# A change to a kernel

A Trainium2 kernel in raw Bass. Each change is traced through the code before it is run; then its result is given, and at the end why.

## The inputs

The reference program's inputs, by name, type and shape:

~~~text
L0_attn_u: float32 [2, 2048, 128]
L0_attn_in_proj_w: float32 [642, 128]
L0_attn_conv_w: float32 [384, 1, 4]
L0_attn_conv_b: float32 [384]
L0_attn_dt_bias: float32 [2]
L0_attn_A_log: float32 [2]
L0_attn_D_param: float32 [2]
L0_attn_norm_w: float32 [256]
L0_attn_out_proj_w: float32 [128, 256]
L0_ffn_gate_w: float32 [8, 128]
L0_ffn_w1: float32 [8, 341, 128]
L0_ffn_w2: float32 [8, 341, 128]
L0_ffn_w3: float32 [8, 128, 341]
~~~

## The kernel

This version passes the check below. Parts that the changes do not touch are left out, as marked.

~~~python
from contextlib import ExitStack
import concourse.bass as bass
from concourse import mybir
F32 = mybir.dt.float32
U32 = mybir.dt.uint32
I32 = mybir.dt.int32
ALU = mybir.AluOpType
ACT = mybir.ActivationFunctionType
AX = mybir.AxisListType
P = 128
LN_EPS = 1e-5
RMS_EPS = 1e-5
DECAY_FLOOR = -104.0
TOP_K = 2
OOB = 65535
def rolled(eng, n, head, tail, unroll, body, done=0):
    first = -(-head // unroll)
    last = (n - tail) // unroll
    for s in range(done, first * unroll):
        body(s // unroll, s % unroll)
    with eng.Fori(first, last, 1) as g:
        for u in range(unroll):
            body(g, u)
    for s in range(last * unroll, n):
        body(s // unroll, s % unroll)
def fixed(i):
    return isinstance(i, int)
def from_(i, k):
    return not fixed(i) or i >= k
def before(i, n):
    return not fixed(i) or i < n
def build(nc, u, in_projT, conv_w, conv_b, dt_bias, A_log, D_param, norm_w, out_projT, gateT, w1T, w2T, w3T, out):
    BATCH, SEQ, D = u.shape
    N = BATCH * SEQ
    TILES = N // P
    Q = 4
    KC = Q // BATCH
    QUADS = TILES // Q
    E, HID = w1T.shape[1], w1T.shape[2]
    DI = norm_w.shape[0] * norm_w.shape[1]
    HEADS = dt_bias.shape[0]
    CONV = conv_b.shape[0] * conv_b.shape[1]
    TAPS = conv_w.shape[2]
    DS = (CONV - DI) // 2
    CT = CONV // P
    HALO = TAPS - 1
    W = Q * P
    SL_ = KC * P
    NL = E + HEADS
    HC = -(-HID // P)
    BLOCKS = (N * TOP_K) // P + E
    ROW = D + 2
    XD = 4
    CD = 4
    R8 = 8
    assert D == P and HEADS == 2 and DI == HEADS * P and DS == 64 and BLOCKS % R8 == 0 and CT == 3
    with ExitStack() as ctx:
        def sb(name, shape, dt=F32):
            return ctx.enter_context(nc.sbuf_tensor(name, shape, dt))
        def sem(name):
            return ctx.enter_context(nc.semaphore(name))
        def sems(name, n):
            return [sem(f"{name}{k}") for k in range(n)]
        sorted_rows = nc.dram_tensor("sorted_rows", [BLOCKS * P, ROW], F32, kind="Internal").ap()
        slot_rows = nc.dram_tensor("slot_rows", [N * TOP_K, D], F32, kind="Internal").ap()
        ecum_rows = nc.dram_tensor("ecum_rows", [TILES * HEADS, P], F32, kind="Internal").ap()
        ident = sb("ident", [P, P])
        upper = sb("upper", [P, P])
        after = sb("after", [P, P])
# ... lines 70 to 77 left out
        w_in = sb("w_in", [P, 2 * DI + 2 * DS + HEADS])
# ... lines 79 to 84 left out
        d_skip = sb("d_skip", [P, HEADS])
        w_norm = sb("w_norm", [P, HEADS])
        w_out = sb("w_out", [P, HEADS, D])
        w12 = sb("w12", [P, E * 2 * HID])
        w3 = sb("w3", [P, E * HC * D])
        w3v = w3[:, :].rearrange("p (e k c) -> p e k c", e=E, k=HC)
        acc = sb("acc", [P, TILES, D])
        xnT = sb("xnT", [P, TILES * P])
        rows = sb("rows", [P, TOP_K, TILES, ROW])
        dest = sb("dest", [P, TOP_K, TILES], U32)
        dt_all = sb("dt_all", [P, TILES, HEADS])
        a_all = sb("a_all", [P, TILES, HEADS])
        w_end = sb("w_end", [P, TILES, HEADS])
        e_tot = sb("e_tot", [P, TILES])
        expert_off = sb("expert_off", [1, 2, BLOCKS], I32)
        state = [[sb(f"state{b}{k}", [P, P]) for k in range(2)] for b in range(BATCH)]
        WORK = 24 * 1024 + 512
        work = sb("work", [P, WORK])
        used = [0]
        def carve(shape, dt=F32):
            n = 1
            for s in shape:
                n *= s
            a = work[:, used[0]:used[0] + n]
            used[0] += n
            assert used[0] <= WORK, used[0]
            if dt is not F32:
                a = a.bitcast(dt)
            if len(shape) == 1:
                return a
            names = "abcd"[:len(shape)]
            return a.rearrange(f"p ({' '.join(names)}) -> p {' '.join(names)}",
                               **{names[k]: shape[k] for k in range(1, len(shape))})
# ... lines 118 to 128 left out
        xn = [carve([Q, D]) for _ in range(2)]
        xnTs = [carve([W]) for _ in range(2)]
# ... lines 131 to 136 left out
        FILL = 8
        fill = carve([FILL, ROW])
        lg = carve([TILES, NL])
        V = [carve([TILES, E]) for _ in range(4)]
        VT = [carve([E, TILES]) for _ in range(5)]
# ... lines 142 to 145 left out
        be = carve([BLOCKS, E])
        bn = carve([BLOCKS])
        sp_ = [carve([TILES, HEADS]) for _ in range(10)]
        minus1 = carve([TILES, HEADS])
        ecum = carve([TILES, HEADS])
        ecT = carve([P])
        used[0] = split
# ... lines 153 to 162 left out
        xg = [carve([P]) for _ in range(2)]
# ... lines 164 to 169 left out
        bank = [ctx.enter_context(nc.psum_tensor(f"bank{k}", [P, 512], F32)) for k in range(8)]
        wts_route = sem("router_weights_in")
        wts = sem("weights_in")
        wts_moe = sem("expert_weights_in")
# ... lines 174 to 179 left out
        w3_zero = sem("w3_zeroed")
        x_in = sems("x_in", XD)
        a_stats, a_mv, a_ve, a_rstd, a_nb, a_norm, a_row, a_tr, a_cpT, a_cpTs, a_lg = (
            sem(n) for n in ("ln_stats", "ln_mean_var", "ln_ve", "ln_rstd", "ln_bias", "ln_normed", "ln_rows",
                             "ln_transposed", "xnT_ready", "xnTs_ready", "logits_ready"))
        v_link = sem("vector_step")
        g_link = sem("gpsimd_step")
# ... lines 187 to 192 left out
        r_off = sem("expert_offsets_ready")
        r_abs = sem("dt_abs_ready")
        r_exp = sem("dt_exp_ready")
        r_na = sem("exp_a_log_ready")
        r_a = sem("decays_ready")
        r_cum = sem("cumulated_ready")
        r_ecum = sem("ecum_ready")
# ... lines 200 to 205 left out
        p_pre, p_z, p_T, p_G, p_D, p_st, p_y, p_O = (
            sem(n) for n in ("conv_in_projected", "z_projected", "x_transposed", "bc_product", "decay_sums",
                             "state_added", "y_ready", "out_projected"))
        s_pre, s_z, s_xs, s_ed, s_sq = (sem(n) for n in ("pre_copied", "z_silued", "conv_silued", "decays_exped",
                                                         "squares_ready"))
        v_halo, v_tap, v_conv, v_xdt, v_bw, v_gT, v_mT, v_S, v_ye, v_yg, v_ms, v_out = (
            sem(n) for n in ("halo_copied", "tap_added", "conv_ready", "xdt_ready", "bw_ready", "gT_ready",
                             "mT_ready", "state_ready", "y_skip_added", "y_gated", "mean_square_ready",
                             "mamba_added"))
# ... lines 215 to 218 left out
        m_pad = sem("pad_zeroed")
# ... lines 220 to 228 left out
        def tiles_view(dram):
            return dram.rearrange("b (i k p) d -> i p b k d", k=KC, p=P)
# ... lines 231 to 234 left out
        def quad(t, i):
            return t[:, bass.ds(Q * i, Q)]
        def take_over_b(eng):
            eng.wait_ge(a_row, TOP_K * QUADS)
            eng.wait_ge(f_out, 16 * BLOCKS // FILL)
            eng.wait_ge(r_ecD, 16)
            eng.wait_ge(r_off, 1)
        @block.sync
        def _(sp):
            def load_x(g, w):
                i = XD * g + w
                if from_(i, XD):
                    sp.wait_ge(a_stats, i - XD + 1)
                for b in range(BATCH):
                    sp.dma_start(acc[:, bass.ds(Q * i + KC * b, KC), :],
                                 u_v[i][:, b]).then_inc(x_in[w], 16)
                if fixed(i) and i == 1:
                    small_weights()
            def small_weights():
                sp.dma_start(w_small[:, 0:E], gateT).then_inc(wts_route, 16)
                sp.dma_start(w_small[:, E:NL], in_projT[:, 2 * DI + 2 * DS:]).then_inc(wts_route, 16)
                sp.dma_start(b_dt[:, :], dt_bias.partition_broadcast(P)).then_inc(wts, 16)
                sp.dma_start(a_log[:, :], A_log.partition_broadcast(P)).then_inc(wts, 16)
                sp.dma_start(d_skip[:, :], D_param.partition_broadcast(P)).then_inc(wts, 16)
                sp.dma_start(w_norm[:, :], norm_w).then_inc(wts, 16)
                sp.dma_start(b_conv[:, :], conv_b).then_inc(wts, 16)
                sp.dma_start(w_conv[:, :, :], conv_w).then_inc(wts, 16)
                sp.dma_start(w_out[:, :, :], out_projT.rearrange("(h p) d -> p h d", p=P)).then_inc(wts, 16)
                sp.dma_start(w_in[:, :], in_projT).then_inc(wts, 16)
            rolled(sp, QUADS, XD, 0, XD, load_x)
            sp.wait_ge(f_set, 1)
            sp.wait_ge(f_meta, 1)
            fv = sorted_rows.rearrange("(p c q) r -> c p (q r)", p=P, q=FILL)
            for c in range(BLOCKS // FILL):
                sp.dma_start(fv[c], fill.rearrange("p q r -> p (q r)")).then_inc(f_out, 16)
            v12 = w12[:, :].rearrange("p (e two h) -> p e two h", e=E, two=2)
            sp.dma_start(v12[:, :, 0, :], w1T).then_inc(wts_moe, 16)
            sp.dma_start(v12[:, :, 1, :], w2T).then_inc(wts_moe, 16)
            sp.wait_ge(w3_zero, 1)
            for k in range(HC):
                m = min(P, HID - k * P)
                sp.dma_start(w3v[0:m, :, k, :], w3T[k * P:k * P + m]).then_inc(wts_moe, 16)
            sp.wait_ge(r_ecS, 1)
            sp.dma_start(ecum_rows, ecT[0:TILES * HEADS, :]).then_inc(r_ecD, 16)
            sp.wait_ge(r_ecD, 16)
# ... lines 280 to 296 left out
            def load_block(g, w):
                if from_(g, 1):
                    sp.wait_ge(m_out[w], 16 * g)
                j = R8 * g + w
                sp.dma_start(xin[w], sorted_v[j]).then_inc(m_in[w], 16)
# ... lines 302 to 304 left out
            def store(g, w):
                i = CD * g + w
                sp.wait_ge(f_res, i + 1)
                for b in range(BATCH):
                    sp.dma_start(out_v[i][:, b], res[w][:, KC * b:KC * b + KC, :]).then_inc(o_out[w], 16)
            def fetch(g, w):
                i = CD * g + w
                if from_(i, CD):
                    sp.wait_ge(f_sum, i - CD + 1)
                for b in range(BATCH):
                    sp.dma_start(ys[w][:, KC * b:KC * b + KC].rearrange("p k s d -> p k (s d)"),
                                 slots_v[i][:, b]).then_inc(y_in[w], 16)
                if from_(i, CD):
                    store(g - 1, w)
# ... lines 319 to 324 left out
        def _(gp):
            def tri(t, pattern, cm, op):
                gp.affine_select(out=t[:, :], in_=t[:, :], compare_op=op, fill=0.0, base=0,
                                 pattern=[[pattern, P]], channel_multiplier=cm).then_inc(c_done, 1)
# ... lines 329 to 353 left out
            def ln(g, w):
                i = 2 * g + w
                if True:
                    gp.wait_ge(a_mv, i + 1)
                    if from_(i, 2):
                        gp.wait_ge(a_norm, i - 1)
                    gp.tensor_tensor(ve[w], mean_var[w][:, :, 1], eps_c[:, :], ALU.add).then_inc(a_ve, 1)
                    gp.tensor_tensor(nmean[w], mean_var[w][:, :, 0], minus_c[:, :], ALU.mult).then_inc(a_ve, 1)
                    gp.wait_ge(a_ve, 2 * i + 2)
                    gp.tensor_tensor(rstd[w], ve[w], neg_half[:, :], ALU.pow).then_inc(a_rstd, 1)
                    gp.wait_ge(a_rstd, i + 1)
                    gp.tensor_tensor(nbias[w], nmean[w], rstd[w], ALU.mult).then_inc(a_nb, 1)
# ... lines 366 to 368 left out
            def link(ins):
                steps[0] += 1
                ins.then_inc(g_link, 1)
                gp.wait_ge(g_link, steps[0])
            def wide2(t):
                return t.unsqueeze(1).to_broadcast([P, TILES, HEADS])
# ... lines 375 to 380 left out
            gp.tensor_tensor(mag, twice, x, ALU.subtract).then_inc(r_abs, 1)
            gp.wait_ge(r_na, 1)
            link(gp.tensor_scalar(neg_a[:, :], neg_a[:, :], -1.0, None, ALU.mult))
            gp.memset(minus1, -1.0).then_inc(g_link, 1)
            steps[0] += 1
            gp.wait_ge(r_exp, 1)
            link(gp.tensor_scalar(den, e, 2.0, None, ALU.add))
            link(gp.tensor_tensor(inv, den, minus1, ALU.pow))
            link(gp.tensor_tensor(s_, e, inv, ALU.mult))
            link(gp.tensor_tensor(s2, s_, s_, ALU.mult))
            link(gp.tensor_scalar(poly, s2, 1.0 / 15, 1.0 / 13, ALU.mult, ALU.add))
# ... lines 392 to 397 left out
            link(gp.tensor_tensor(inv, dt_all[:, :, :], wide2(neg_a[:, :]), ALU.mult))
            gp.tensor_scalar(a_all[:, :, :], inv, DECAY_FLOOR, None, ALU.max).then_inc(r_a, 1)
            def make_aU(i):
                for h in range(HEADS):
                    if i >= 1:
                        gp.wait_ge(p_D, HEADS * i)
                    gp.tensor_tensor(aU[:, h, :].rearrange("p (m t) -> p m t", m=Q),
                                     upper[:, :].unsqueeze(1).to_broadcast([P, Q, P]),
                                     quad(a_all, i)[:, :, h].unsqueeze(2).to_broadcast([P, Q, P]),
                                     ALU.mult).then_inc(g_aU, 1)
            def make_ce(q):
                v = q % 2
                gp.wait_ge(c_in[v], 16 * HEADS * (q // 2 + 1))
                gp.wait_ge(e_in[v], 16 * HEADS * (q // 2 + 1))
                if q >= 1:
                    gp.wait_ge(p_y, KC * q)
                gp.tensor_tensor(ce, cd[v], ebc[v].rearrange("p m t -> p (m t)"), ALU.mult).then_inc(g_ce, 1)
            def scatter(i, m):
                r = Q * i + m
                for s in range(TOP_K):
                    gp.indirect_dma_start(
                        out=sorted_rows, out_offset=bass.IndirectOffsetOnAxis(ap=dest[:, s, r:r + 1], axis=0),
                        in_=rows[:, s, r, :], in_offset=None).then_inc(sc_in, 16)
# ... lines 421 to 437 left out
            def put(g, w):
                gp.wait_ge(m_yo, R8 * g + w + 1)
                gp.wait_ge(m_in[w], 16 * (g + 1))
                gp.indirect_dma_start(
                    out=slot_rows, out_offset=bass.IndirectOffsetOnAxis(ap=xin[w][:, D + 1:D + 2].bitcast(U32), axis=0),
                    in_=yo[w], in_offset=None, bounds_check=bound, oob_is_err=False).then_inc(m_out[w], 16)
# ... lines 444 to 446 left out
        def _(act):
# ... lines 448 to 461 left out
            def evac_pre(g, w):
                i = 2 * g + w
                for c in range(CT):
                    act.wait_ge(p_pre, CT * i + c + 1)
                    if from_(i, 1):
                        act.wait_ge(v_halo, i)
                        act.wait_ge(s_xs, CT * (i - 1) + c + 1)
                    act.activation(pre[w][:, c, :, HALO:],
                                   bank[c % 2][:, :].rearrange("p (b t) -> p b t", b=BATCH), ACT.Copy)
                    act.activation(conv[:, c, :], bank[c % 2][:, :], ACT.Copy,
                                   scale=w_conv[:, c, TAPS - 1:TAPS]).then_inc(s_pre, 1)
            def silu_z(g, w):
                i = 2 * g + w
                for h in range(HEADS):
                    act.wait_ge(p_z, HEADS * i + h + 1)
                    if from_(i, 2):
                        act.wait_ge(v_yg, HEADS * (i - 1))
                    act.activation(zs[w][:, h, :], bank[1 - h][:, :], ACT.Silu).then_inc(s_z, 1)
            def silu_conv(g, w):
                i = 2 * g + w
                for c in range(CT):
                    act.wait_ge(v_conv, CT * i + c + 1)
                    if from_(i, 2):
                        act.wait_ge(p_T, CT * (i - 1))
                        act.wait_ge(p_G, i - 1)
                        act.wait_ge(v_yg, HEADS * (i - 1))
                        act.wait_ge(g_ce, i - 1)
                    act.activation(xT[w][:, c, :] if c < HEADS else bcT[w], conv[:, c, :], ACT.Silu,
                                   bias=b_conv[:, c:c + 1]).then_inc(s_xs, 1)
            act.wait_ge(wts, 128)
            act.activation(neg_a[:, :], a_log[:, :], ACT.Exp).then_inc(r_na, 1)
            evac_pre(0, 0)
            act.wait_ge(r_abs, 1)
            act.activation(sp_[4], sp_[3], ACT.Exp, scale=-1.0).then_inc(r_exp, 1)
            act.wait_ge(r_d, 1)
            act.activation(ex_top, tn[2], ACT.Exp).then_inc(r_ex, 1)
            silu_z(0, 0)
            silu_conv(0, 0)
# ... lines 500 to 509 left out
            def scan(g, w):
                i = 2 * g + w
                q, r = i - 1, i - 2
                if from_(i, 1) and before(i, QUADS + 1):
                    for h in range(HEADS):
                        act.wait_ge(p_D, HEADS * q + h + 1)
                        if from_(i, 2):
                            act.wait_ge(v_mT, HEADS * (q - 1) + h + 1)
                        act.activation(ed[h], bank[4 if h == 0 else 7][:, :], ACT.Exp).then_inc(s_ed, 1)
                if before(i, QUADS):
                    evac_pre(g, w)
                if from_(i, 2):
                    for h in range(HEADS):
                        act.wait_ge(v_yg, HEADS * r + h + 1)
                        if from_(i, 3):
                            act.wait_ge(p_O, r)
                        act.activation(sq[:, h, :], yg[:, h, :], ACT.Square).then_inc(s_sq, 1)
                if before(i, QUADS):
                    silu_z(g, w)
                    silu_conv(g, w)
            take_over_b(act)
            rolled(act, QUADS + 2, 4, 2, 2, scan, done=1)
            def evac_rows(i, w):
                v = w % 2
                act.wait_ge(m_T, i + 1)
                if from_(i, 2):
                    act.wait_ge(m_h2, i - 1)
                act.activation(xg[v], bank[5 + v][:, 0:P], ACT.Copy).then_inc(m_xg, 1)
            evac_rows(0, 0)
            def moe(g, w):
                j = R8 * g + w
                v = w % 2
                if before(j, BLOCKS):
                    act.wait_ge(m_h1, j + 1)
                    if from_(j, 2):
                        act.wait_ge(m_a, j - 1)
                    act.activation(s1[v][:, 0:HID], bank[v][:, 0:HID], ACT.Silu).then_inc(m_s, 1)
                if before(j + 1, BLOCKS):
                    evac_rows(j + 1, w + 1)
                if from_(j, 2):
                    o = (w - 2) % R8
                    act.wait_ge(m_o, j - 1)
                    if from_(j, R8 + 2):
                        act.wait_ge(m_out[o], 16 * (g if w >= 2 else g - 1))
                    act.activation(yo[o], bank[7][:, 0:D], ACT.Copy).then_inc(m_yo, 1)
            rolled(act, BLOCKS + 2, R8 + 2, 3, R8, moe)
        @block.vector
        def _(ve_):
            link_n = [0]
            def link(ins):
                link_n[0] += 1
                ins.then_inc(v_link, 1)
                ve_.wait_ge(v_link, link_n[0])
            ve_.memset(fill.rearrange("p q r -> p (q r)"), 0.0).then_inc(f_set, 1)
            ve_.wait_ge(f_set, 1)
            ve_.memset(fill[:, :, D + 1].bitcast(U32), OOB).then_inc(f_meta, 1)
            ve_.memset(w3[:, :], 0.0).then_inc(w3_zero, 1)
            for b in range(BATCH):
                s = ve_.memset(state[b][0][:, :], 0.0)
            s.then_inc(s_zero, 1)
            def ln(g, w4):
# ... lines 571 to 574 left out
                    for m in range(Q):
                        s = ve_.bn_stats(stats[w][:, m, :], acc[:, Q * i + m, :])
                    s.then_inc(a_stats, 1)
                if from_(i, 2):
                    ve_.wait_ge(a_norm, i - 1)
                    ve_.wait_ge(c_done, 11 + TOP_K * BATCH)
                    for s in range(TOP_K):
                        ve_.tensor_copy(quad(rows[:, s], i - 2)[:, :, 0:D], xn[w]).then_inc(a_row, 1)
                    ve_.wait_ge(a_tr, i - 1)
                    if from_(i, 4):
                        ve_.wait_ge(a_lg, i - 3)
                    ve_.wait_ge(a_cpT, i - 1)
                    if before(i, QUADS):
                        ve_.wait_ge(a_nb, i - 1)
                        ve_.wait_ge(a_stats, i + 1)
                    ve_.tensor_copy(xnTs[w], bank[w][:, :]).then_inc(a_cpTs, 1)
                else:
                    ve_.wait_ge(a_stats, i + 1)
                if before(i, QUADS):
                    for m in range(Q):
                        s = ve_.bn_aggr(mean_var[w][:, m, :], stats[w][:, m, :])
                    s.then_inc(a_mv, 1)
            rolled(ve_, QUADS + 2, 4, 2, XD, ln)
            def wide(t, n, width):
                return t.unsqueeze(2).to_broadcast([P, n, width])
            def mid(t, n, width):
                return t.unsqueeze(1).to_broadcast([P, n, width])
            def halo(g, w):
                i, v = 2 * g + w, 1 - w
                ve_.wait_ge(s_pre, CT * i)
                ve_.tensor_copy(pre[w][:, :, :, 0:HALO].rearrange("p s b t -> p (s b) t"),
                                pre[v][:, :, :, SL_:SL_ + HALO].rearrange("p s b t -> p (s b) t")
                                ).then_inc(v_halo, 1)
            def conv_taps(g, w, c):
                i = 2 * g + w
                if c == 0:
                    ve_.wait_ge(v_halo, i + 1)
                o = conv[:, c, :].rearrange("p (b t) -> p b t", b=BATCH)
                for k in range(HALO):
                    if k == 0:
                        ve_.wait_ge(s_pre, CT * i + c + 1)
                    else:
                        ve_.wait_ge(v_tap, (HALO - 1) * (CT * i + c) + k)
                    ve_.scalar_tensor_tensor(out=o, in0=pre[w][:, c, :, k:k + SL_], scalar=w_conv[:, c, k:k + 1],
                                             in1=o, op0=ALU.mult, op1=ALU.add
                                             ).then_inc(v_tap if k < HALO - 1 else v_conv, 1)
# ... lines 621 to 638 left out
            ve_.tensor_tensor(tn[2], tn[1], tn[0], ALU.subtract).then_inc(r_d, 1)
            ve_.tensor_tensor(VT[0], hot[0].rearrange("p r e -> p e r"), hot[1].rearrange("p r e -> p e r"),
                              ALU.add).then_inc(r_mask, 1)
            ve_.wait_ge(wts, 128)
            for c in range(CT):
                conv_taps(0, 0, c)
            ve_.wait_ge(r_ex, 1)
# ... lines 646 to 674 left out
                                   en[4][0:1].unsqueeze(1).to_broadcast([1, BLOCKS, E]), ALU.is_ge))
            link(ve_.tensor_reduce(bn[0:1], be[0:1], AX.X, ALU.add))
            link(ve_.tensor_scalar(bn[0:1], bn[0:1], float(E - 1), None, ALU.min))
            ve_.tensor_scalar(expert_off[:, 0, :], bn[0:1], float(2 * HID), None, ALU.mult)
            ve_.tensor_scalar(expert_off[:, 1, :], bn[0:1], float(HC * D), None, ALU.mult).then_inc(r_off, 1)
            ve_.wait_ge(wts, 128)
            for h in range(HEADS):
                link(ve_.tensor_scalar(w_out[:, h, :], w_out[:, h, :], w_norm[:, h:h + 1], None, ALU.mult))
# ... lines 683 to 701 left out
            def scan(g, w):
# ... lines 703 to 707 left out
                if has_r:
                    for h in range(HEADS):
# ... lines 710 to 713 left out
                        ve_.scalar_tensor_tensor(out=yg[:, h, :], in0=xT[w][:, h, :], scalar=d_skip[:, h:h + 1],
                                                 in1=bank[5 + h][:, :], op0=ALU.mult, op1=ALU.add).then_inc(v_ye, 1)
                    for h in range(HEADS):
                        ve_.wait_ge(v_ye, HEADS * r + h + 1)
                        ve_.wait_ge(s_z, HEADS * r + h + 1)
                        ve_.tensor_tensor(yg[:, h, :], yg[:, h, :], zs[w][:, h, :], ALU.mult).then_inc(v_yg, 1)
                if has_i:
                    halo(g, w)
                    conv_taps(g, w, 0)
                if has_q:
                    for h in range(HEADS):
                        ve_.wait_ge(p_T, CT * q + h + 1)
                        if from_(i, 3):
                            ve_.wait_ge(p_y, KC * (q - 1))
                        ve_.tensor_tensor(xdt[v][:, :, h, :], bank[2 + h][:, :].rearrange("p (m t) -> p m t", m=Q),
                                          quad(dt_all, q)[:, :, h].unsqueeze(2).to_broadcast([P, Q, P]),
                                          ALU.mult).then_inc(v_xdt, 1)
                    ve_.wait_ge(p_T, CT * q + 3)
                    if from_(i, 2):
                        ve_.wait_ge(p_st, q)
                    for h in range(HEADS):
# ... lines 735 to 761 left out
                if has_r:
                    ve_.wait_ge(g_rms, r + 1)
                    for m in range(Q):
                        a = acc[:, Q * r + m, :]
                        o = ve_.scalar_tensor_tensor(out=a, in0=bank[4][:, P * m:P * m + P],
                                                     scalar=rms[w][:, m:m + 1], in1=a, op0=ALU.mult, op1=ALU.add)
                    o.then_inc(v_out, 1)
            take_over_b(ve_)
            rolled(ve_, QUADS + 2, 4, 2, 2, scan, done=1)
            ve_.wait_ge(s_xs, CT * QUADS)
            for v in range(2):
                z = ve_.memset(am[v][:, HID:], 0.0)
            z.then_inc(m_pad, 1)
            def moe(g, w):
                j = R8 * g + w
                v = w % 2
                if from_(j, 1) and before(j, BLOCKS + 1):
                    ve_.wait_ge(m_ta, j)
                    if from_(j, 3):
                        ve_.wait_ge(m_o, j - 2)
                    ve_.tensor_copy(amT[1 - v], bank[4][:, 0:HC * P]).then_inc(m_aT, 1)
                if before(j, BLOCKS):
                    ve_.wait_ge(m_h2, j + 1)
                    ve_.wait_ge(m_s, j + 1)
                    if from_(j, 2):
                        ve_.wait_ge(m_ta, j - 1)
                    ve_.scalar_tensor_tensor(out=am[v][:, 0:HID], in0=bank[2 + v][:, 0:HID],
                                             scalar=xin[w][:, D:D + 1], in1=s1[v][:, 0:HID],
                                             op0=ALU.mult, op1=ALU.mult).then_inc(m_a, 1)
# ... lines 791 to 794 left out
            def combine(g, w):
                i = CD * g + w
                ve_.wait_ge(y_in[w], 16 * BATCH * (g + 1))
                if from_(i, CD):
                    ve_.wait_ge(o_out[w], 16 * BATCH * g)
                ve_.tensor_tensor(res[w], ys[w][:, :, 0, :], ys[w][:, :, 1, :], ALU.add).then_inc(f_sum, 1)
                ve_.wait_ge(f_sum, i + 1)
                ve_.tensor_tensor(res[w], res[w], quad(acc, i), ALU.add).then_inc(f_res, 1)
            rolled(ve_, QUADS, CD, 0, CD, combine)
        @block.tensor
        def _(pe):
            pe.wait_ge(c_done, 11 + TOP_K * BATCH)
            def ln(g, w):
# ... lines 808 to 816 left out
                if before(i, QUADS):
                    pe.wait_ge(a_norm, i + 1)
                    if from_(i, 2):
                        pe.wait_ge(a_cpT, i - 1)
                    for m in range(Q):
                        t = pe.transpose(bank[w][:, P * m:P * m + P], xn[w][:, m, :], ident[:, :])
                    t.then_inc(a_tr, 1)
            rolled(pe, QUADS + 2, 4, 2, 2, ln)
            pe.wait_ge(wts, 128)
            pe.wait_ge(a_cpT, QUADS)
            pe.wait_ge(a_cpTs, QUADS)
            def project_conv(g, w):
                i = 2 * g + w
                for c in range(CT):
                    if c == 0 and from_(i, 1):
                        pe.wait_ge(s_z, HEADS * i)
                    if c == 1 and from_(i, 3):
                        pe.wait_ge(v_ms, i - 2)
                    if c == 2:
                        pe.wait_ge(s_pre, CT * i + 1)
                    pe.matmul(bank[c % 2][:, :], w_in[:, DI + P * c:DI + P * c + P], xnT[:, bass.ds(W * i, W)],
                              start=True, stop=True).then_inc(p_pre, 1)
            def project_z(g, w):
                i = 2 * g + w
                for h in range(HEADS):
                    pe.wait_ge(s_pre, CT * i + 2 + h)
                    pe.matmul(bank[1 - h][:, :], w_in[:, P * h:P * h + P], xnT[:, bass.ds(W * i, W)],
                              start=True, stop=True).then_inc(p_z, 1)
            project_conv(0, 0)
            project_z(0, 0)
            pe.wait_ge(r_mask, 1)
            mask = VT[0].rearrange("p e r -> p (e r)")
            pe.matmul(bank[5][:, 0:E * TILES], earlier[:, :], mask, start=True, stop=True)
            pe.matmul(bank[6][:, 0:E * TILES], ones[:, :], mask, start=True, stop=True).then_inc(r_cnt, 1)
            pe.wait_ge(r_a, 1)
            C2 = TILES * HEADS
# ... lines 853 to 861 left out
            def scan(g, w):
# ... lines 863 to 865 left out
                if has_q:
                    for h in range(HEADS):
                        pe.wait_ge(g_aU, HEADS * q + h + 1)
                        if from_(i, 3) and h == 0:
                            pe.wait_ge(v_out, r)
                        if from_(i, 2) and h == 1:
                            pe.wait_ge(v_S, KC * q)
                        pe.matmul(bank[4 if h == 0 else 7][:, :], after[:, :], aU[:, h, :],
                                  start=True, stop=True).then_inc(p_D, 1)
                if before(i, QUADS):
                    project_conv(g, w)
                if has_q:
                    for h in range(HEADS):
                        pe.wait_ge(s_xs, CT * q + h + 1)
                        if from_(i, 2):
                            pe.wait_ge(v_bw if h == 0 else v_gT, q)
                        for m in range(Q):
                            t = pe.transpose(bank[2 + h][:, P * m:P * m + P], xT[v][:, h, P * m:P * m + P], ident[:, :])
                        t.then_inc(p_T, 1)
                    pe.wait_ge(s_xs, CT * q + 3)
                    pe.wait_ge(v_xdt, HEADS * q + 1)
                    for m in range(Q):
                        t = pe.transpose(bank[2][:, P * m:P * m + P], bcT[v][:, P * m:P * m + P], ident[:, :])
# ... lines 889 to 892 left out
                        t = pe.matmul(bank[3][:, P * m:P * m + P], bcT[v][0:DS, P * m:P * m + P],
                                      cd[v][0:DS, P * m:P * m + P], start=True, stop=True)
                    t.then_inc(p_G, 1)
                if before(i, QUADS):
                    project_z(g, w)
                if from_(i, 2):
                    pe.wait_ge(v_yg, HEADS * (r + 1))
# ... lines 900 to 902 left out
                    if before(i, QUADS):
                        pe.wait_ge(s_z, HEADS * i + 1)
                    for m in range(Q):
                        for h in range(HEADS):
# ... lines 907 to 937 left out
                                t = pe.matmul(o, state[b][k][DS * h:DS * h + DS, :],
                                              ce[DS * h:DS * h + DS, P * m:P * m + P], start=False, stop=True)
                        t.then_inc(p_y, 1)
            rolled(pe, QUADS + 2, 4, 2, 2, scan, done=1)
            pe.wait_ge(wts_moe, 16 * (2 + HC))
            pe.wait_ge(r_off, 1)
            pe.wait_ge(m_pad, 1)
            pe.wait_ge(v_ye, HEADS * QUADS)
            pe.wait_ge(v_S, KC * QUADS)
            def turn_rows(g, w):
                j = R8 * g + w
                v = w % 2
                pe.wait_ge(m_in[w], 16 * (g + 1))
                if from_(j, 2):
                    pe.wait_ge(m_xg, j - 1)
                pe.transpose(bank[5 + v][:, 0:P], xin[w][:, 0:D], ident[:, :]).then_inc(m_T, 1)
            turn_rows(0, 0)
            def moe(g, w):
                j = R8 * g + w
                v = w % 2
                if before(j, BLOCKS):
                    off = pe.value_load(expert_off[0:1, 0, bass.ds(j, 1)], min_val=0, max_val=(E - 1) * 2 * HID)
                    pe.wait_ge(m_xg, j + 1)
                    if from_(j, 2):
                        pe.wait_ge(m_s, j - 1)
                    elif j == 1:
                        pe.wait_ge(v_ms, QUADS)
                        pe.wait_ge(v_out, QUADS)
                    pe.matmul(bank[v][:, 0:HID], xg[v], w12[:, bass.ds(off, HID)], start=True, stop=True
                              ).then_inc(m_h1, 1)
                    if from_(j, 2):
                        pe.wait_ge(m_a, j - 1)
                    pe.matmul(bank[2 + v][:, 0:HID], xg[v], w12[:, bass.ds(off + HID, HID)], start=True, stop=True
                              ).then_inc(m_h2, 1)
                if before(j + 1, BLOCKS):
                    turn_rows(g if w < R8 - 1 else g + 1, (w + 1) % R8)
                if from_(j, 1) and before(j, BLOCKS + 1):
                    pe.wait_ge(m_a, j)
                    if from_(j, 2):
                        pe.wait_ge(m_aT, j - 1)
                    for k in range(HC):
                        t = pe.transpose(bank[4][:, P * k:P * k + P], am[1 - v][:, P * k:P * k + P], ident[:, :])
                    t.then_inc(m_ta, 1)
                if from_(j, 2):
                    off3 = pe.value_load(expert_off[0:1, 1, bass.ds(j - 2, 1)], min_val=0, max_val=(E - 1) * HC * D)
                    pe.wait_ge(m_aT, j - 1)
                    if from_(j, 3):
                        pe.wait_ge(m_yo, j - 2)
                    for k in range(HC):
                        t = pe.matmul(bank[7][:, 0:D], amT[v][:, P * k:P * k + P],
                                      w3[:, bass.ds(off3 + D * k, D)], start=(k == 0), stop=(k == HC - 1))
                    t.then_inc(m_o, 1)
            rolled(pe, BLOCKS + 2, 3, 3, R8, moe)
def kernel(**inputs):
    import numpy as np
    import concourse.bacc as bacc
    from concourse.bass_utils import run_bass_kernel_spmd
    a = {k: np.asarray(v) for k, v in inputs.items()}
    conv_w = a["L0_attn_conv_w"]
    laid = {
        "u": a["L0_attn_u"],
        "in_projT": a["L0_attn_in_proj_w"].T,
        "conv_w": conv_w.reshape(-1, 128, conv_w.shape[2]).transpose(1, 0, 2),
        "conv_b": a["L0_attn_conv_b"].reshape(-1, 128).T,
        "dt_bias": a["L0_attn_dt_bias"],
        "A_log": a["L0_attn_A_log"],
        "D_param": a["L0_attn_D_param"],
        "norm_w": a["L0_attn_norm_w"].reshape(-1, 128).T,
        "out_projT": a["L0_attn_out_proj_w"].T,
        "gateT": a["L0_ffn_gate_w"].T,
        "w1T": a["L0_ffn_w1"].transpose(2, 0, 1),
        "w2T": a["L0_ffn_w2"].transpose(2, 0, 1),
        "w3T": a["L0_ffn_w3"].transpose(2, 0, 1),
    }
    nc = bacc.Bacc("TRN2", target_bir_lowering=False, num_devices=1)
    arrays, args = {}, []
    for name, x in laid.items():
        x = np.ascontiguousarray(x)
        arrays["in_" + name] = x
        args.append(nc.dram_tensor("in_" + name, x.shape, mybir.dt.from_np(x.dtype), kind="ExternalInput").ap())
    out = nc.dram_tensor("out_0", laid["u"].shape, F32, kind="ExternalOutput").ap()
    build(nc, *args, out)
    r = run_bass_kernel_spmd(nc, [arrays], core_ids=[0])
    return r.results[0]["out_0"]
~~~

## The check

Each version is built for the chip and then run in the instruction-level simulator with its race detector on. The run must end, and the outputs must be finite and agree with the reference within bounds. A version can fail by a data race, a semaphore race, a deadlock, NaN or inf, wrong values, a read of memory that it has not written, or a refusal by the build. The simulator fills memory that was never written with NaN and refuses most reads of bytes that still belong to an earlier tile.

## Change 1, to the kernel above

~~~diff
--- before.py
+++ after.py
@@ -85,9 +85,9 @@
         d_skip = sb("d_skip", [P, HEADS])
         w_norm = sb("w_norm", [P, HEADS])
         w_out = sb("w_out", [P, HEADS, D])
-        w12 = sb("w12", [P, E * 2 * HID])
-        w3 = sb("w3", [P, E * HC * D])
-        w3v = w3[:, :].rearrange("p (e k c) -> p e k c", e=E, k=HC)
+        EW = 2 * HID + HC * D
+        w_exp = sb("w_exp", [P, E * EW])
+        w_exp_v = w_exp[:, :].rearrange("p (e n) -> p e n", e=E)
         acc = sb("acc", [P, TILES, D])
         xnT = sb("xnT", [P, TILES * P])
         rows = sb("rows", [P, TOP_K, TILES, ROW])
@@ -96,7 +96,7 @@
         a_all = sb("a_all", [P, TILES, HEADS])
         w_end = sb("w_end", [P, TILES, HEADS])
         e_tot = sb("e_tot", [P, TILES])
-        expert_off = sb("expert_off", [1, 2, BLOCKS], I32)
+        expert_off = sb("expert_off", [1, 2 + BLOCKS], I32)
         state = [[sb(f"state{b}{k}", [P, P]) for k in range(2)] for b in range(BATCH)]
         WORK = 24 * 1024 + 512
         work = sb("work", [P, WORK])
@@ -146,7 +146,6 @@
         be = carve([BLOCKS, E])
         bn = carve([BLOCKS])
         sp_ = [carve([TILES, HEADS]) for _ in range(10)]
-        minus1 = carve([TILES, HEADS])
         ecum = carve([TILES, HEADS])
         ecT = carve([P])
         used[0] = split
@@ -193,6 +192,8 @@
         r_off = sem("expert_offsets_ready")
         r_abs = sem("dt_abs_ready")
         r_exp = sem("dt_exp_ready")
+        r_den = sem("series_divisor_ready")
+        r_inv = sem("series_divisor_inverted")
         r_na = sem("exp_a_log_ready")
         r_a = sem("decays_ready")
         r_cum = sem("cumulated_ready")
@@ -267,13 +268,12 @@
             fv = sorted_rows.rearrange("(p c q) r -> c p (q r)", p=P, q=FILL)
             for c in range(BLOCKS // FILL):
                 sp.dma_start(fv[c], fill.rearrange("p q r -> p (q r)")).then_inc(f_out, 16)
-            v12 = w12[:, :].rearrange("p (e two h) -> p e two h", e=E, two=2)
-            sp.dma_start(v12[:, :, 0, :], w1T).then_inc(wts_moe, 16)
-            sp.dma_start(v12[:, :, 1, :], w2T).then_inc(wts_moe, 16)
+            sp.dma_start(w_exp_v[:, :, 0:HID], w1T).then_inc(wts_moe, 16)
+            sp.dma_start(w_exp_v[:, :, HID:2 * HID], w2T).then_inc(wts_moe, 16)
             sp.wait_ge(w3_zero, 1)
             for k in range(HC):
                 m = min(P, HID - k * P)
-                sp.dma_start(w3v[0:m, :, k, :], w3T[k * P:k * P + m]).then_inc(wts_moe, 16)
+                sp.dma_start(w_exp_v[0:m, :, 2 * HID + D * k:2 * HID + D * k + D], w3T[k * P:k * P + m]).then_inc(wts_moe, 16)
             sp.wait_ge(r_ecS, 1)
             sp.dma_start(ecum_rows, ecT[0:TILES * HEADS, :]).then_inc(r_ecD, 16)
             sp.wait_ge(r_ecD, 16)
@@ -381,11 +381,9 @@
             gp.tensor_tensor(mag, twice, x, ALU.subtract).then_inc(r_abs, 1)
             gp.wait_ge(r_na, 1)
             link(gp.tensor_scalar(neg_a[:, :], neg_a[:, :], -1.0, None, ALU.mult))
-            gp.memset(minus1, -1.0).then_inc(g_link, 1)
-            steps[0] += 1
             gp.wait_ge(r_exp, 1)
-            link(gp.tensor_scalar(den, e, 2.0, None, ALU.add))
-            link(gp.tensor_tensor(inv, den, minus1, ALU.pow))
+            gp.tensor_scalar(den, e, 2.0, None, ALU.add).then_inc(r_den, 1)
+            gp.wait_ge(r_inv, 1)
             link(gp.tensor_tensor(s_, e, inv, ALU.mult))
             link(gp.tensor_tensor(s2, s_, s_, ALU.mult))
             link(gp.tensor_scalar(poly, s2, 1.0 / 15, 1.0 / 13, ALU.mult, ALU.add))
@@ -490,9 +488,9 @@
                                    bias=b_conv[:, c:c + 1]).then_inc(s_xs, 1)
             act.wait_ge(wts, 128)
             act.activation(neg_a[:, :], a_log[:, :], ACT.Exp).then_inc(r_na, 1)
-            evac_pre(0, 0)
             act.wait_ge(r_abs, 1)
             act.activation(sp_[4], sp_[3], ACT.Exp, scale=-1.0).then_inc(r_exp, 1)
+            evac_pre(0, 0)
             act.wait_ge(r_d, 1)
             act.activation(ex_top, tn[2], ACT.Exp).then_inc(r_ex, 1)
             silu_z(0, 0)
@@ -528,7 +526,7 @@
                     silu_z(g, w)
                     silu_conv(g, w)
             take_over_b(act)
-            rolled(act, QUADS + 2, 4, 2, 2, scan, done=1)
+            rolled(act, QUADS + 1, 4, 1, 2, scan, done=1)
             def evac_rows(i, w):
                 v = w % 2
                 act.wait_ge(m_T, i + 1)
@@ -536,6 +534,7 @@
                     act.wait_ge(m_h2, i - 1)
                 act.activation(xg[v], bank[5 + v][:, 0:P], ACT.Copy).then_inc(m_xg, 1)
             evac_rows(0, 0)
+            scan(QUADS // 2, 1)
             def moe(g, w):
                 j = R8 * g + w
                 v = w % 2
@@ -563,7 +562,7 @@
             ve_.memset(fill.rearrange("p q r -> p (q r)"), 0.0).then_inc(f_set, 1)
             ve_.wait_ge(f_set, 1)
             ve_.memset(fill[:, :, D + 1].bitcast(U32), OOB).then_inc(f_meta, 1)
-            ve_.memset(w3[:, :], 0.0).then_inc(w3_zero, 1)
+            ve_.memset(w_exp_v[(HID % P) // 32 * 32:, :, EW - D:], 0.0).then_inc(w3_zero, 1)
             for b in range(BATCH):
                 s = ve_.memset(state[b][0][:, :], 0.0)
             s.then_inc(s_zero, 1)
@@ -575,25 +574,28 @@
                     for m in range(Q):
                         s = ve_.bn_stats(stats[w][:, m, :], acc[:, Q * i + m, :])
                     s.then_inc(a_stats, 1)
+                def copy_rows(s):
+                    ve_.tensor_copy(quad(rows[:, s], i - 2)[:, :, 0:D], xn[w]).then_inc(a_row, 1)
                 if from_(i, 2):
                     ve_.wait_ge(a_norm, i - 1)
                     ve_.wait_ge(c_done, 11 + TOP_K * BATCH)
-                    for s in range(TOP_K):
-                        ve_.tensor_copy(quad(rows[:, s], i - 2)[:, :, 0:D], xn[w]).then_inc(a_row, 1)
-                    ve_.wait_ge(a_tr, i - 1)
-                    if from_(i, 4):
-                        ve_.wait_ge(a_lg, i - 3)
-                    ve_.wait_ge(a_cpT, i - 1)
                     if before(i, QUADS):
                         ve_.wait_ge(a_nb, i - 1)
                         ve_.wait_ge(a_stats, i + 1)
-                    ve_.tensor_copy(xnTs[w], bank[w][:, :]).then_inc(a_cpTs, 1)
+                    copy_rows(0)
                 else:
                     ve_.wait_ge(a_stats, i + 1)
                 if before(i, QUADS):
                     for m in range(Q):
                         s = ve_.bn_aggr(mean_var[w][:, m, :], stats[w][:, m, :])
                     s.then_inc(a_mv, 1)
+                if from_(i, 2):
+                    copy_rows(1)
+                    ve_.wait_ge(a_tr, i - 1)
+                    if from_(i, 4):
+                        ve_.wait_ge(a_lg, i - 3)
+                    ve_.wait_ge(a_cpT, i - 1)
+                    ve_.tensor_copy(xnTs[w], bank[w][:, :]).then_inc(a_cpTs, 1)
             rolled(ve_, QUADS + 2, 4, 2, XD, ln)
             def wide(t, n, width):
                 return t.unsqueeze(2).to_broadcast([P, n, width])
@@ -639,6 +641,8 @@
             ve_.tensor_tensor(tn[2], tn[1], tn[0], ALU.subtract).then_inc(r_d, 1)
             ve_.tensor_tensor(VT[0], hot[0].rearrange("p r e -> p e r"), hot[1].rearrange("p r e -> p e r"),
                               ALU.add).then_inc(r_mask, 1)
+            ve_.wait_ge(r_den, 1)
+            ve_.reciprocal(sp_[6], sp_[5]).then_inc(r_inv, 1)
             ve_.wait_ge(wts, 128)
             for c in range(CT):
                 conv_taps(0, 0, c)
@@ -675,8 +679,8 @@
                                    en[4][0:1].unsqueeze(1).to_broadcast([1, BLOCKS, E]), ALU.is_ge))
             link(ve_.tensor_reduce(bn[0:1], be[0:1], AX.X, ALU.add))
             link(ve_.tensor_scalar(bn[0:1], bn[0:1], float(E - 1), None, ALU.min))
-            ve_.tensor_scalar(expert_off[:, 0, :], bn[0:1], float(2 * HID), None, ALU.mult)
-            ve_.tensor_scalar(expert_off[:, 1, :], bn[0:1], float(HC * D), None, ALU.mult).then_inc(r_off, 1)
+            ve_.memset(expert_off[:, 0:2], 0.0)
+            ve_.tensor_scalar(expert_off[:, 2:], bn[0:1], float(EW), None, ALU.mult).then_inc(r_off, 1)
             ve_.wait_ge(wts, 128)
             for h in range(HEADS):
                 link(ve_.tensor_scalar(w_out[:, h, :], w_out[:, h, :], w_norm[:, h:h + 1], None, ALU.mult))
@@ -717,9 +721,6 @@
                         ve_.wait_ge(v_ye, HEADS * r + h + 1)
                         ve_.wait_ge(s_z, HEADS * r + h + 1)
                         ve_.tensor_tensor(yg[:, h, :], yg[:, h, :], zs[w][:, h, :], ALU.mult).then_inc(v_yg, 1)
-                if has_i:
-                    halo(g, w)
-                    conv_taps(g, w, 0)
                 if has_q:
                     for h in range(HEADS):
                         ve_.wait_ge(p_T, CT * q + h + 1)
@@ -728,6 +729,10 @@
                         ve_.tensor_tensor(xdt[v][:, :, h, :], bank[2 + h][:, :].rearrange("p (m t) -> p m t", m=Q),
                                           quad(dt_all, q)[:, :, h].unsqueeze(2).to_broadcast([P, Q, P]),
                                           ALU.mult).then_inc(v_xdt, 1)
+                if has_i:
+                    halo(g, w)
+                    conv_taps(g, w, 0)
+                if has_q:
                     ve_.wait_ge(p_T, CT * q + 3)
                     if from_(i, 2):
                         ve_.wait_ge(p_st, q)
@@ -825,24 +830,24 @@
             pe.wait_ge(wts, 128)
             pe.wait_ge(a_cpT, QUADS)
             pe.wait_ge(a_cpTs, QUADS)
-            def project_conv(g, w):
-                i = 2 * g + w
-                for c in range(CT):
-                    if c == 0 and from_(i, 1):
-                        pe.wait_ge(s_z, HEADS * i)
-                    if c == 1 and from_(i, 3):
-                        pe.wait_ge(v_ms, i - 2)
-                    if c == 2:
-                        pe.wait_ge(s_pre, CT * i + 1)
-                    pe.matmul(bank[c % 2][:, :], w_in[:, DI + P * c:DI + P * c + P], xnT[:, bass.ds(W * i, W)],
-                              start=True, stop=True).then_inc(p_pre, 1)
+            def project_conv(g, w, c):
+                i = 2 * g + w
+                if c == 0 and from_(i, 1):
+                    pe.wait_ge(s_z, HEADS * i)
+                if c == 1 and from_(i, 3):
+                    pe.wait_ge(v_ms, i - 2)
+                if c == 2:
+                    pe.wait_ge(s_pre, CT * i + 1)
+                pe.matmul(bank[c % 2][:, :], w_in[:, DI + P * c:DI + P * c + P], xnT[:, bass.ds(W * i, W)],
+                          start=True, stop=True).then_inc(p_pre, 1)
             def project_z(g, w):
                 i = 2 * g + w
                 for h in range(HEADS):
                     pe.wait_ge(s_pre, CT * i + 2 + h)
                     pe.matmul(bank[1 - h][:, :], w_in[:, P * h:P * h + P], xnT[:, bass.ds(W * i, W)],
                               start=True, stop=True).then_inc(p_z, 1)
-            project_conv(0, 0)
+            for c in range(CT):
+                project_conv(0, 0, c)
             project_z(0, 0)
             pe.wait_ge(r_mask, 1)
             mask = VT[0].rearrange("p e r -> p (e r)")
@@ -872,8 +877,6 @@
                             pe.wait_ge(v_S, KC * q)
                         pe.matmul(bank[4 if h == 0 else 7][:, :], after[:, :], aU[:, h, :],
                                   start=True, stop=True).then_inc(p_D, 1)
-                if before(i, QUADS):
-                    project_conv(g, w)
                 if has_q:
                     for h in range(HEADS):
                         pe.wait_ge(s_xs, CT * q + h + 1)
@@ -882,6 +885,10 @@
                         for m in range(Q):
                             t = pe.transpose(bank[2 + h][:, P * m:P * m + P], xT[v][:, h, P * m:P * m + P], ident[:, :])
                         t.then_inc(p_T, 1)
+                if before(i, QUADS):
+                    project_conv(g, w, 0)
+                    project_conv(g, w, 1)
+                if has_q:
                     pe.wait_ge(s_xs, CT * q + 3)
                     pe.wait_ge(v_xdt, HEADS * q + 1)
                     for m in range(Q):
@@ -893,6 +900,8 @@
                         t = pe.matmul(bank[3][:, P * m:P * m + P], bcT[v][0:DS, P * m:P * m + P],
                                       cd[v][0:DS, P * m:P * m + P], start=True, stop=True)
                     t.then_inc(p_G, 1)
+                if before(i, QUADS):
+                    project_conv(g, w, 2)
                 if before(i, QUADS):
                     project_z(g, w)
                 if from_(i, 2):
@@ -938,7 +947,7 @@
                                 t = pe.matmul(o, state[b][k][DS * h:DS * h + DS, :],
                                               ce[DS * h:DS * h + DS, P * m:P * m + P], start=False, stop=True)
                         t.then_inc(p_y, 1)
-            rolled(pe, QUADS + 2, 4, 2, 2, scan, done=1)
+            rolled(pe, QUADS + 1, 4, 1, 2, scan, done=1)
             pe.wait_ge(wts_moe, 16 * (2 + HC))
             pe.wait_ge(r_off, 1)
             pe.wait_ge(m_pad, 1)
@@ -952,22 +961,28 @@
                     pe.wait_ge(m_xg, j - 1)
                 pe.transpose(bank[5 + v][:, 0:P], xin[w][:, 0:D], ident[:, :]).then_inc(m_T, 1)
             turn_rows(0, 0)
+            offs = []
             def moe(g, w):
                 j = R8 * g + w
                 v = w % 2
+                if w == 0:
+                    n = R8 + 2 if before(j, BLOCKS) else 2
+                    _, offs[:] = nc.values_load_multi_w_load_instructions(
+                        expert_off[0:1, bass.ds(R8 * g, n)], engines=[mybir.EngineType.PE],
+                        min_val=0, max_val=(E - 1) * EW,
+                        skip_runtime_bounds_check_because="VectorE has clamped the expert to 0 .. E - 1")
                 if before(j, BLOCKS):
-                    off = pe.value_load(expert_off[0:1, 0, bass.ds(j, 1)], min_val=0, max_val=(E - 1) * 2 * HID)
+                    off = offs[w + 2]
                     pe.wait_ge(m_xg, j + 1)
                     if from_(j, 2):
                         pe.wait_ge(m_s, j - 1)
                     elif j == 1:
                         pe.wait_ge(v_ms, QUADS)
-                        pe.wait_ge(v_out, QUADS)
-                    pe.matmul(bank[v][:, 0:HID], xg[v], w12[:, bass.ds(off, HID)], start=True, stop=True
+                    pe.matmul(bank[v][:, 0:HID], xg[v], w_exp[:, bass.ds(off, HID)], start=True, stop=True
                               ).then_inc(m_h1, 1)
                     if from_(j, 2):
                         pe.wait_ge(m_a, j - 1)
-                    pe.matmul(bank[2 + v][:, 0:HID], xg[v], w12[:, bass.ds(off + HID, HID)], start=True, stop=True
+                    pe.matmul(bank[2 + v][:, 0:HID], xg[v], w_exp[:, bass.ds(off + HID, HID)], start=True, stop=True
                               ).then_inc(m_h2, 1)
                 if before(j + 1, BLOCKS):
                     turn_rows(g if w < R8 - 1 else g + 1, (w + 1) % R8)
@@ -975,19 +990,23 @@
                     pe.wait_ge(m_a, j)
                     if from_(j, 2):
                         pe.wait_ge(m_aT, j - 1)
+                    else:
+                        pe.wait_ge(v_out, QUADS)
                     for k in range(HC):
                         t = pe.transpose(bank[4][:, P * k:P * k + P], am[1 - v][:, P * k:P * k + P], ident[:, :])
                     t.then_inc(m_ta, 1)
                 if from_(j, 2):
-                    off3 = pe.value_load(expert_off[0:1, 1, bass.ds(j - 2, 1)], min_val=0, max_val=(E - 1) * HC * D)
+                    off = offs[w]
                     pe.wait_ge(m_aT, j - 1)
                     if from_(j, 3):
                         pe.wait_ge(m_yo, j - 2)
                     for k in range(HC):
                         t = pe.matmul(bank[7][:, 0:D], amT[v][:, P * k:P * k + P],
-                                      w3[:, bass.ds(off3 + D * k, D)], start=(k == 0), stop=(k == HC - 1))
+                                      w_exp[:, bass.ds(off + 2 * HID + D * k, D)], start=(k == 0), stop=(k == HC - 1))
                     t.then_inc(m_o, 1)
-            rolled(pe, BLOCKS + 2, 3, 3, R8, moe)
+            moe(0, 0)
+            scan(QUADS // 2, 1)
+            rolled(pe, BLOCKS + 2, 3, 3, R8, moe, done=1)
 def kernel(**inputs):
     import numpy as np
     import concourse.bacc as bacc
~~~

### Trace

1. Hunks in order.
 - `w12` and `w3` merge into `w_exp` [P, E*EW], `EW = 2 * HID + HC * D`, with view `w_exp_v`.
 - `expert_off` becomes [1, 2+BLOCKS].
 - `minus1` goes; semaphores `r_den` and `r_inv` arrive.
 - The sync engine's expert DMAs retarget to slices of `w_exp_v`.
 - GpSimd drops the `minus1` memset and the pow; it waits on `r_inv`.
 - ScalarE does the dt Exp before `evac_pre(0, 0)`. Its scan becomes `rolled(act, QUADS + 1, 4, 1, 2, ...)`, with `scan(QUADS // 2, 1)` after `evac_rows(0, 0)`.
 - - VectorE: a narrower w3 memset, `copy_rows` split in `ln`, a reciprocal, `expert_off` rewritten, halo and `conv_taps(g, w, 0)` moved behind xdt.
 - TensorE: `project_conv` per c and interleaved; scan shortened; batched offset load in `moe`; the `v_out` wait moved to the bank 4 transposes; the last scan placed after `moe(0, 0)`.

2. Does `w_exp` keep its zero padding? The memset covers partitions from `(HID % P) // 32 * 32` up, columns `EW-D:`, the last w3 chunk. Earlier chunks are full, since m = P there. The last chunk's DMA fills 0:m, and the memset starts at or below m. The DMA follows `sp.wait_ge(w3_zero, 1)`. The w1 and w2 DMAs touch columns 0 to 2*HID only, so nothing overlaps them.

3. Do the offsets index correctly? Block b sits at entry b+2. With w == 0 in group g, entries 8g to 8g+9 load; `offs[w + 2]` is block 8g+w and `offs[w]` is block j-2. First trip: `moe(0, 0)` loads entries 0 to 9, with 0 and 1 zeroed by the memset and unused; `offs[w]` is first read at j = 2, where it is entry 2 (block 0). The last full group, g = BLOCKS/8 - 1, reaches entry BLOCKS+1, the final one. At j = BLOCKS, n = 2 gives blocks BLOCKS-2 and BLOCKS-1. The maximum (E-1)*EW matches the clamp. The write carries `r_off`, which TensorE awaits.

4. Can the reciprocal handshake lock? VectorE waits `r_den`; GpSimd raises it after `r_exp`; ScalarE raises that after `r_abs`, no longer behind `evac_pre`. Of other engines' semaphores, GpSimd waits only `r_na` in the printed lines between. `den` is written before `r_den` and `inv` before `r_inv`. That `sp_[5]` and `sp_[6]` are `den` and `inv` lies in lines left out. The removed memset took its `g_link` increment and its `steps[0] += 1` together, so the count stays consistent.

5. `copy_rows` in `ln`: both copies read `xn[w]` after `a_norm`; copy 1 merely moves behind the aggregation. `a_row` still gains TOP_K per quad. The `a_nb` wait still precedes `bn_aggr`. TensorE's wait for ScalarE's read of its transpose bank is on `a_cpT`, outside this hunk.

6. Scan reordering in the middle, i = 3, q = 2. TensorE now transposes x into banks 2 and 3 (p_T), then conv c = 0 and 1, then the bc transpose after `v_xdt` 2q+1, then c = 2. VectorE makes xdt first, needing p_T alone, then halo and `conv_taps(g, w, 0)`. c = 2 waits `s_pre` CT*i+1, raised by ScalarE after p_pre c = 0 and `v_halo` i. `v_halo` comes from the preceding iteration's quad count and does not need c = 2. VectorE's halo for i waits `s_pre` CT*i, all of quad i-1. No cycle shows here, apart from the left-out lines.

7. The tail: do the loop counts agree? For ScalarE and TensorE, first = 2 and last = (QUADS+1-1)//2 = QUADS//2, as before. The remainder is s = QUADS only, so i = QUADS+1 is run by the separate `scan(QUADS // 2, 1)`. With QUADS even, every i runs once. VectorE still runs i = QUADS+1 inside `rolled(ve_, QUADS + 2, 4, 2, 2, scan, done=1)`.

8. What does TensorE wait for before that last scan? After i = QUADS come `pe.wait_ge(wts_moe, ...)`, `r_off`, `pe.wait_ge(m_pad, 1)`, `v_ye` HEADS*QUADS and `v_S`. Then `turn_rows(0, 0)`, `moe(0, 0)`, and only then `scan(QUADS // 2, 1)`. The hunk keeps the `m_pad` wait as context.
 `v_ye` HEADS*QUADS can be met: it needs y of quad QUADS-1, which TensorE produced at i = QUADS as q.
 `m_pad` is raised at `z.then_inc(m_pad, 1)`, on VectorE, after its whole `rolled(...)` and `ve_.wait_ge(s_xs, CT * QUADS)`. So VectorE must finish its i = QUADS+1 trip first.

9. Can VectorE finish i = QUADS+1 without the moved scans? There r = QUADS-1. It adds the skip and gates with z (`v_yg` = HEADS*QUADS). Then it meets `ve_.wait_ge(g_rms, r + 1)`, value QUADS, and reads `bank[4]`, the out-projection of quad QUADS-1, scaled by `rms[w]`.
 That quad's squares come from ScalarE's `act.activation(sq[:, h, :], yg[:, h, :], ACT.Square)` at i = QUADS+1, now behind `evac_rows(0, 0)`. That call waits `act.wait_ge(m_T, i + 1)`, value 1, raised by TensorE's `turn_rows(0, 0)`, which sits after the `m_pad` wait.
 The projection itself is TensorE's work under `pe.wait_ge(v_yg, HEADS * (r + 1))` in the moved scan, also after the `m_pad` wait.

10. Could g_rms reach QUADS another way? The GpSimd norm and the mean-square lines are left out. The printed `mean_square_ready`, `squares_ready` and the `rms[w]` use tie the last quad's scale to its squares. Even with an early g_rms, a VectorE wait on the last `out_projected` would block on TensorE, and omitting it would read bank 4 before its data.
 The ring is: TensorE at `m_pad`; VectorE at its last norm, before `m_pad`; ScalarE at `m_T`, before the last squares; `m_T` again at TensorE. Before the change TensorE and ScalarE ran i = QUADS+1 ahead of these waits, so the ring was open. The `am` memset reads nothing from the scan, yet it stands behind it in VectorE's program order; each engine has its own instruction stream and meets its waits in that order.

11. Remaining places: `moe(0, 0)` needs no `v_out`, and the bank 4 transposes now wait `v_out` QUADS. Those waits allow the overlap, but they come later than the stall.

12. Ranking: the offset, weight and reciprocal changes close. The ring of steps 8 to 10 is independent of timing and is met at the end of the scan on every schedule. The forecast is a deadlock: TensorE held at `pe.wait_ge(m_pad, 1)`, VectorE at its last `g_rms` wait, ScalarE at `m_T`.

Verdict before the run: it deadlocks (chance of passing: 4 in 100).

### Result

The version deadlocked.

~~~text
DeadlockException: Deadlock detected!
simulate(): machine quiescent with 6 timeline(s) still parked — deadlock:
  Core 0: DVE waits for PE, PE waits for DVE.
  The program has branches, so an instruction said to be still to come may never run.
  Core 0: DVE is stuck at I-2632 (EventSemaphore, just before kernel.py:764): out_projected (Sem155) is 7 and must be >= 8. PE I-3649 (Matmult, kernel.py:919) would add 1, but comes 25 instructions after I-3593, where PE is stuck.
  Core 0: PE is stuck at I-3593 (EventSemaphore, just before kernel.py:962): pad_zeroed (Sem188) is 0 and must be >= 1. DVE I-2641 (Memset, kernel.py:778) would add 1, but comes 7 instructions after I-2632, where DVE is stuck.
  Core 0: SP is stuck at I-4847 (FusedRegOps, just before kernel.py:301): expert_rows_out0 (Sem199) is 0 and must be >= 16. PL I-733 (DMACopy, kernel.py:439) would add 16, but comes 4 instructions after I-727, where PL is stuck; 8 more instructions would add to it.
  Core 0: PL is stuck at I-727 (EventSemaphore, just before kernel.py:434): mean_square_ready (Sem171) is 7 and must be >= 8. DVE I-2633 (TensorScalarPtr, kernel.py:764) would add 1, but comes 1 instruction after I-2632, where DVE is stuck.
  Core 0: ACT is stuck at I-1419 (Activation, kernel.py:535): rows_transposed (Sem189) is 0 and must be >= 1. PE I-3595 (Matmult, kernel.py:962) would add 1, but comes 2 instructions after I-3593, where PE is stuck; 23 more instructions would add to it.
~~~

## Trying a fix

Steps 8 to 10 found this ring: PE waits for `pad_zeroed` (0, needs 1), DVE for `out_projected` (7, needs 8), ACT for `rows_transposed`. The pad is first read by the `am` transposes at j = 1, so the `m_pad` wait belongs after PE's last scan.

~~~diff
--- before.py
+++ after.py
@@ -951,5 +951,4 @@
             pe.wait_ge(wts_moe, 16 * (2 + HC))
             pe.wait_ge(r_off, 1)
-            pe.wait_ge(m_pad, 1)
             pe.wait_ge(v_ye, HEADS * QUADS)
             pe.wait_ge(v_S, KC * QUADS)
@@ -1007,4 +1006,5 @@
             moe(0, 0)
             scan(QUADS // 2, 1)
+            pe.wait_ge(m_pad, 1)
             rolled(pe, BLOCKS + 2, 3, 3, R8, moe, done=1)
 def kernel(**inputs):
~~~

`turn_rows(0, 0)` can release ScalarE, and the last scan then supplies the projection before TensorE waits for the pad. The waits on `v_ye` and `v_S` still guard banks 5, 6 and 2. The risk is that `xg` or `s1` shares work space with scan tensors through carvings left out, since the early wait also ordered those writes after VectorE's scan. A pass is more likely than such a race. Chance of passing: 77 in 100.

The patched version passed the check.

The run confirms that the deadlock is gone (not run on a chip) and finds no race over the work space, which the try guessed from left-out carvings. The patch opens the ring but over-orders. The `m_pad` wait precedes all of j = 1, and VectorE raises it after its last `v_out`, so the overlap sought by the moved `v_out` wait is lost. Beside that wait, before the `am` transposes, would do. ScalarE at `rows_transposed` is no part of the ring.

## Why change 1 failed

The rule comes from the code and the message: each engine meets its waits in program order, so a wait moved ahead of work also holds whatever that work would release. Before the change TensorE's last scan trip came ahead of `pe.wait_ge(m_pad, 1)`, which kept the ring open. The Trainium skill's overview gives each engine its own instruction stream, joined only by semaphores, so a chip would hang too (not run).

The trace in hindsight. Steps 8 and 9 decided it: TensorE held at `m_pad`, VectorE in its last trip before raising it.

The closing words of step 12, "VectorE at its last `g_rms` wait", are false: the message has VectorE waiting for `out_projected`, and it is GpSimd that waits for `mean_square_ready`. Step 10 had allowed for that wait. ScalarE at `m_T`, which step 10 put in the ring, is a bystander; the cycle is VectorE and TensorE.

The place of VectorE's blocking wait lay in left-out lines, and step 10 inferred it. Step 6 says that `xdt` needs `p_T` alone, which is false: at i = 3 the printed code also has `ve_.wait_ge(p_y, KC * (q - 1))`, which an earlier trip satisfies, so no cycle comes of it. The reordered trips of step 6, left-out lines included, ran until the last trip. The first result left the expert offsets untested, but the patched version keeps them and passes. Step 11 was right that the `v_out` wait allows an overlap; the patched version's earlier `m_pad` wait takes it away.

To carry over. When work is moved behind a wait, check whether the engine that raises that wait's semaphore must first get past a wait of its own that the moved work satisfies, directly or through other engines. Here that wait stood in VectorE's own copy of the moved trip.
